# A change to a kernel

A Trainium2 kernel in raw Bass. Each change is traced through the code before it is run; then its result is given, and at the end why.

## The inputs

From the reference program:

~~~python
kernel_name = 'mk_adaln_d1_jaxref_r8_79fd5a'
_drawn_inputs = setup_inputs
def setup_inputs(seed: int=0):
    np.random.seed(seed)
    _w = jnp.asarray
    def _L0_attn_setup():
        import jax, jax.numpy as jnp
        import numpy as np
        B, S, E = (2, 256, 128)
        H, W_SIZE = (16, 128)
        D = E // H
        key = jax.random.key(seed)
        ks = jax.random.split(key, 7)
        std = 1.0 / np.sqrt(E)
        return {'x': jax.random.normal(ks[0], (B, S, E), dtype=jnp.float32), 'Wq': jax.random.normal(ks[1], (E, E), dtype=jnp.float32) * std, 'bq': jax.random.normal(ks[2], (E,), dtype=jnp.float32) * std, 'Wk': jax.random.normal(ks[3], (E, E), dtype=jnp.float32) * std, 'bk': jax.random.normal(ks[4], (E,), dtype=jnp.float32) * std, 'Wv': jax.random.normal(ks[5], (E, E), dtype=jnp.float32) * std, 'bv': jax.random.normal(ks[6], (E,), dtype=jnp.float32) * std}
    _L0_attn_in = _L0_attn_setup()
    def _L0_ffn_setup():
        import jax, jax.numpy as jnp
        import numpy as np
        D_MODEL = 128
        N_EXPERTS = 8
        TOP_K = 2
        FFN_HIDDEN = 4 * D_MODEL
        key = jax.random.key(seed)
        ks = jax.random.split(key, 6)
        def xavier(k, shape):
            fan_in, fan_out = (shape[-2], shape[-1])
            lim = jnp.sqrt(6.0 / (fan_in + fan_out))
            return jax.random.uniform(k, shape, jnp.float32, -lim, lim)
        x = jax.random.normal(ks[0], (4, 256, D_MODEL), jnp.float32)
        w_gate = xavier(ks[1], (N_EXPERTS, D_MODEL))
        W1 = xavier(ks[2], (N_EXPERTS, D_MODEL, FFN_HIDDEN))
        b1 = jnp.zeros((N_EXPERTS, FFN_HIDDEN), jnp.float32)
        W2 = xavier(ks[3], (N_EXPERTS, FFN_HIDDEN, D_MODEL))
        b2 = jnp.zeros((N_EXPERTS, D_MODEL), jnp.float32)
        return {'x': x, 'w_gate': w_gate, 'W1': W1, 'b1': b1, 'W2': W2, 'b2': b2}
    _L0_ffn_in = _L0_ffn_setup()
    _L0_c = _w((lambda *s: np.random.randn(*s).astype(np.float32) * 0.05)(32, 128))
    _L0_wmod = _w((lambda *s: np.random.randn(*s).astype(np.float32) * 0.05)(128, 6 * 128) * 128 ** (-0.5))
    _d = {'L0_attn_x': _L0_attn_in['x'], 'L0_attn_Wq': _L0_attn_in['Wq'], 'L0_attn_bq': _L0_attn_in['bq'], 'L0_attn_Wk': _L0_attn_in['Wk'], 'L0_attn_bk': _L0_attn_in['bk'], 'L0_attn_Wv': _L0_attn_in['Wv'], 'L0_attn_bv': _L0_attn_in['bv'], 'L0_ffn_w_gate': _L0_ffn_in['w_gate'], 'L0_ffn_W1': _L0_ffn_in['W1'], 'L0_ffn_b1': _L0_ffn_in['b1'], 'L0_ffn_W2': _L0_ffn_in['W2'], 'L0_ffn_b2': _L0_ffn_in['b2'], 'L0_c': _L0_c, 'L0_wmod': _L0_wmod}
    _x0 = _d['L0_attn_x']
    _d['L0_attn_x'] = jax.random.normal(jax.random.fold_in(jax.random.key(seed), 1), (32, 256, 128), dtype=_x0.dtype)
    del _x0
    return _d
def setup_inputs(seed=0):
    import zlib
    import numpy as np
    out = dict(_drawn_inputs(seed))
    spreads = {'L0_ffn_b1': (0.0, 0.764), 'L0_ffn_b2': (0.0, 0.611)}
    factors = {'L0_attn_bq': 8.0, 'L0_attn_bk': 8.0, 'L0_attn_bv': 8.0}
    for name, (base, spread) in spreads.items():
        noise = np.random.default_rng([zlib.crc32(name.encode()), seed]).standard_normal(out[name].shape)
        drawn = base * np.exp(spread * noise) if base else spread * noise
        out[name] = jnp.asarray(drawn.astype(out[name].dtype))
    for name, factor in factors.items():
        out[name] = (out[name] * factor).astype(out[name].dtype)
    return out
~~~

## The kernel

This version passes the check below. Parts that the changes do not touch are left out, as marked.

~~~python
from contextlib import ExitStack
import concourse.bass as bass
from concourse import mybir
P = 128
F32 = mybir.dt.float32
F32R = mybir.dt.float32r
BF16 = mybir.dt.bfloat16
I32 = mybir.dt.int32
ALU = mybir.AluOpType
ACT = mybir.ActivationFunctionType
AX_X = mybir.AxisListType.X
NB, S, E = 32, 256, 128
H, D = 16, 8
TOK = NB * S
WINDOW = 128
NBLK = S // WINDOW
HG = 4
GB = H // HG
CB = 2
CG = CB * GB
CT = CB * S
NT = CT // P
CHUNKS = NB // CB
GROUPS = CHUNKS * CG
R = S // H
C = S // R
CQ = C // 4
BODY = 2 * CG
BODIES = GROUPS // BODY
LAG = 15
SLOT = 32
SHIFT = 3 * D
NV = D + 1
EPS = 1e-5
MASKED = -1.0e30
U32 = mybir.dt.uint32
NE, TOPK = 8, 2
HID = 512
HC = HID // P
EXP = 2 * HID + HC + E
ROW = E + 2
TR = 256
REGION = TOK
STEPS = -(-(TOPK * TOK + NE * (TR - 1)) // (4 * TR)) * 4
SU = 4
TAB_STEPS = 20
POOL_SETUP = 31
FIN = 4
DVE_BIAS, DVE_SILU, DVE_WEIGHTS, DVE_MOD = 9, 21, 31, 51
def after(eng, sem, count):
    if not isinstance(count, int) or count > 0:
        eng.wait_ge(sem, count)
def live(i, n):
    return not isinstance(i, int) or 0 <= i < n
# ... lines 55 to 64 left out
NEWTON = 3
RSTD_STEPS = 3 + 3 * NEWTON
# ... lines 67 to 90 left out
def build(nc, x, wq, bq, wk, bk, wv, bv, w_gate, w1, b1, w2, b2, cond, wmod, out):
    with ExitStack() as ctx:
        def sb(name, shape, dt=F32):
            return ctx.enter_context(nc.sbuf_tensor(name, shape, dt))
        def passing(scope, name, shape, dt=F32):
            return scope.enter_context(nc.sbuf_tensor(name, shape, dt))
        def psum(name):
            return ctx.enter_context(nc.psum_tensor(name, [P, 512], F32))
        def sem(name):
            return ctx.enter_context(nc.semaphore(name))
        def dram(name, shape):
            return nc.dram_tensor(name, shape, F32, kind="Internal").ap()
        mod_rows = dram("mod_rows", [NB, 6, E])
# ... lines 104 to 110 left out
        pP = [psum("pPa"), psum("pPb")]
        pB = psum("pB")
        ident = sb("ident", [P, P])
# ... lines 114 to 117 left out
        row_id = sb("row_id", [P, 1], I32)
        row_bits = sb("row_bits", [P, 1], I32)
        low_mask = sb("low_mask", [P, 2])
        quad = sb("quad", [P, 1])
        bias_ind = sb("bias_ind", [P, 4, P], BF16)
        w_slot = sb("w_slot", [P, 2, C, SLOT])
        wvT = sb("wvT", [P, E])
        experts = sb("experts", [P, NE, EXP])
        bias_rep = experts[0:1, :, :].rearrange("o x n -> o (x n)")[:, 0:24 * 256].bitcast(BF16).rearrange(
            "o (r m) -> o r m", m=512)
        bias_lhs = sb("bias_lhs", [P, 2, CQ, P], BF16)
        bv_all = sb("bv_all", [P, E])
        scaleT = sb("scaleT", [P, 2, NB])
        shiftT = sb("shiftT", [P, 2, NB])
# ... lines 132 to 144 left out
        nshiftT = sb("nshiftT", [HG * NBLK, 2, P], F32R)
        with ExitStack() as setup:
            w_nat = passing(setup, "w_nat", [P, 3, E])
            bias_row = passing(setup, "bias_row", [1, 2, E])
            bias_rest = passing(setup, "bias_rest", [1, 2, E])
            bias_part = passing(setup, "bias_part", [1, 3, 2, E], BF16)
            c_in = passing(setup, "c_in", [P, E])
            c_exp = passing(setup, "c_exp", [P, E])
            siluT = passing(setup, "siluT", [P, NB])
# ... lines 154 to 181 left out
        wgT = sb("wgT", [P, NE])
# ... lines 183 to 236 left out
        s_ld = sem("s_ld")
        s_pool0 = sem("s_pool0")
        s_dve0 = sem("s_dve0")
        s_act0 = sem("s_act0")
        s_pe0 = sem("s_pe0")
        s_biasl = sem("s_biasl")
        s_mod = sem("s_mod")
        s_x = [sem("s_x0"), sem("s_x1")]
        s_stats = sem("s_stats")
# ... lines 246 to 254 left out
        s_q = sem("s_q")
        s_k = sem("s_k")
        s_v = sem("s_v")
        s_vst = sem("s_vst")
        s_vr = sem("s_vr")
# ... lines 260 to 285 left out
        s_ldx = sem("s_ldx")
# ... lines 287 to 332 left out
        s_fb = sem("s_fb")
        s_fc = sem("s_fc")
        s_fs = sem("s_fs")
        NLD = 8
        def hid_bank(r, c):
            bank = (pS1, pS2)[r][c // 2]
            return bank[:, (c % 2) * TR:(c % 2 + 1) * TR]
        def apart(eng, sem, count):
            if not isinstance(count, int):
                count = eng.to_reg(count)
                eng.wait_ge(s_ld, 16 * NLD)
            after(eng, sem, count)
        block = ctx.enter_context(nc.Block())
# ... lines 346 to 348 left out
        def rows_of(ap, i, n=1):
            return ap[bass.ds(i, n)]
        @block.sync
        def _(sp):
            for n, w in enumerate((wq, wk, wv)):
                sp.dma_start(w_nat[:, n, :], w).then_inc(s_ld, 16)
            for n, b in enumerate((bq, bk)):
                sp.dma_start(bias_row[0:1, n, :], b.rearrange("(o e) -> o e", o=1)).then_inc(s_ld, 16)
            sp.dma_start(bv_all[:, :], bv.rearrange("(o e) -> o e", o=1).to_broadcast([P, E])).then_inc(s_ld, 16)
            sp.wait_ge(s_pool0, 1)
            sp.dma_start(c_in[0:NB, :], cond).then_inc(s_ld, 16)
            sp.dma_start(wmod_sb[:, :, :], wmod.rearrange("k (m e) -> k m e", m=6)).then_inc(s_ld, 16)
            def load_x_at(t, par):
                apart(sp, s_xn, NT * (t - 1))
                sp.dma_start(x_in[:, par, :, :].rearrange("p (b k) e -> p b k e", b=CB),
                             rows_of(x_tok, CB * t, CB).rearrange("b p k e -> p b k e")).then_inc(s_x[par], 16)
            load_x_at(0, 0)
            load_x_at(1, 1)
            sp.wait_ge(s_pool0, 2)
            sp.wait_ge(s_dve0, DVE_BIAS)
            sp.dma_start(bias_lhs[0:12, :, :, :].rearrange("r n c m -> r n (c m)"),
                         bias_rep.rearrange("o (r n) m -> o r n m", n=2)).then_inc(s_biasl, 16)
            sp.wait_ge(s_biasl, 16)
            sp.dma_start(experts[:, :, 0:HID], w1.rearrange("x p n -> p x n")).then_inc(s_ldx, 16)
            for e in range(NE):
                sp.dma_start(experts[:, e, HID + HC:2 * HID + HC].rearrange("p (c d) -> p c d", c=HC),
                             w2[e].rearrange("(c p) d -> p c d", p=P)).then_inc(s_ldx, 16)
            sp.dma_start(experts[:, :, 2 * HID + HC:EXP],
                         b2.rearrange("(o x) d -> o x d", o=1).broadcast_to([P, NE, E])).then_inc(s_ldx, 16)
            sp.dma_start(b1_rows[:, :], b1.rearrange("x (c p) -> (x c) p", p=P)).then_inc(s_ldx, 16)
            sp.dma_start(wg_rows[:, :], w_gate).then_inc(s_ldx, 16)
            sp.wait_ge(s_dve0, DVE_MOD)
            sp.dma_start(mod_rows, mod_sb[:, :, :]).then_inc(s_mod, 16)
            sp.wait_ge(s_mod, 16)
            def store_v(u):
                apart(sp, s_v, u + 1)
                sp.dma_start(rows_of(v_rows, u).rearrange("o (a p) e -> p (o a) e", p=P),
                             v_tok[:, :, :]).then_inc(s_vst, 16)
# ... lines 387 to 395 left out
            def spread_q(u, par):
                apart(sp, s_q, CQ * (u + 1))
                apart(sp, s_s2, CG * HG * (u - 1))
                for h in range(HG):
                    rows = slice(SLOT * h, SLOT * h + SLOT)
                    sp.dma_start(q_diag[rows, par, :, h, :].bitcast(F32),
                                 q_pack[rows, :, :].bitcast(F32)).then_inc(s_qb, 16)
            store_v(0)
            load_v(0, 0)
            sp.wait_ge(s_pool0, 3)
            spread_q(0, 0)
            sp.wait_ge(s_pool0, POOL_SETUP)
            for e in range(NE):
                sp.dma_start(x_expert[e * REGION:e * REGION + TR].rearrange("(a p) w -> p a w", p=P),
                             pad_rows[:, :, :]).then_inc(s_pad, 16)
            def slot(it, g):
                G, T, s = BODY * it + g, 2 * it + g // CG, g % CG
                par = (g // CG) % 2
                if s == 2 and live(T + 2, CHUNKS):
                    load_x_at(T + 2, par)
                if live(G - 1, GROUPS):
                    apart(sp, s_tmcp, G)
                    gp = (g - 1) % BODY
                    for h in range(HG):
                        row = SLOT * h + SHIFT
                        sp.dma_start(
                            q_diag[row:row + 1, gp // CG, gp % CG, h, :].bitcast(F32).rearrange("o (k i) -> o k i", k=NBLK),
                            nshiftT[NBLK * h:NBLK * h + NBLK, (g - 1) % 2, :].bitcast(F32)).then_inc(s_m[(g - 1) % 2], 16)
                if s == 1 and live(T + 1, CHUNKS) and live(T, CHUNKS):
                    store_v(T + 1)
                if s == 4 and live(T + 1, CHUNKS) and live(T, CHUNKS):
                    load_v(T + 1, 1 - par)
                if s == 5 and live(T + 1, CHUNKS) and live(T, CHUNKS):
                    spread_q(T + 1, 1 - par)
                if g % GB == 2 and live(GB * it + g // GB - 2, NB):
                    B = GB * it + g // GB - 2
                    apart(sp, s_h2, B)
                    sp.dma_start(cs_all[:, :, :], rows_of(mod_rows, B)[:, 3:5, :].broadcast_to([P, 2, E])).then_inc(s_cs, 16)
                if g % GB == 1:
                    B = GB * it + g // GB
                    if live(B, NB):
                        apart(sp, s_fin, B - 1)
                        sp.dma_start(x_res[:, B_par(g), :, :],
                                     rows_of(x_tok, B).rearrange("b p k e -> p (b k) e")).then_inc(s_xr[B_par(g)], 16)
                        sp.dma_start(ga_all[:, B_par(g), :],
                                     rows_of(mod_rows, B)[:, 2, :].to_broadcast([P, E])).then_inc(s_xr[B_par(g)], 16)
                    if live(B - 2, NB):
                        apart(sp, s_fin, B - 1)
                        sp.dma_start(rows_of(x_mid_tok, B - 2).rearrange("b p k e -> p (b k) e"),
                                     x_new[:, B_par(g), :, :]).then_inc(s_st[B_par(g)], 16)
# ... lines 446 to 489 left out
        @block.gpsimd
        def _(pool):
            pool.memset(c_in[:, :], 0.0).then_inc(s_pool0, 1)
            pool.memset(bias_lhs[:, :, :, :], 0.0).then_inc(s_pool0, 1)
            pool.memset(q_diag[:, :, :, :, :].bitcast(F32).rearrange("p a g h i -> p (a g h i)"), 0.0).then_inc(s_pool0, 1)
            pool.memset(ident[:, :], 0.0).then_inc(s_pool0, 1)
            pool.memset(tri[:, :, :], 1.0).then_inc(s_pool0, 1)
            pool.memset(neg[:, :, :], 0.0).then_inc(s_pool0, 1)
            pool.memset(nfloor[:, :], 0.0).then_inc(s_pool0, 1)
            pool.memset(v_slot[:, :, :, :, :, :].rearrange("p a k g h d -> p (a k g h d)"), 0.0).then_inc(s_pool0, 1)
            pool.iota(row_id[:, :], pattern=[[0, 1]], base=0, channel_multiplier=1).then_inc(s_pool0, 1)
            pool.wait_ge(s_pool0, 9)
            pool.memset(v_slot[:, :, :, :, :, D:D + 1].rearrange("p a k g h d -> p (a k g h) d"), 1.0).then_inc(s_pool0, 1)
            pool.affine_select(out=ident[:, :], in_=ident[:, :], compare_op=ALU.not_equal, fill=1.0, base=0,
                               pattern=[[-1, P]], channel_multiplier=1).then_inc(s_pool0, 1)
            pool.affine_select(out=tri[:, 0, :], in_=tri[:, 0, :], compare_op=ALU.is_ge, fill=0.0, base=0,
                               pattern=[[-1, P]], channel_multiplier=1).then_inc(s_pool0, 1)
            pool.affine_select(out=tri[:, 1, :], in_=tri[:, 1, :], compare_op=ALU.is_ge, fill=0.0, base=-1,
                               pattern=[[1, P]], channel_multiplier=-1).then_inc(s_pool0, 1)
            pool.affine_select(out=neg[:, 0, :], in_=neg[:, 0, :], compare_op=ALU.is_gt, fill=MASKED, base=0,
                               pattern=[[-1, P]], channel_multiplier=1).then_inc(s_pool0, 1)
            pool.affine_select(out=neg[:, 1, :], in_=neg[:, 1, :], compare_op=ALU.is_ge, fill=MASKED, base=0,
                               pattern=[[1, P]], channel_multiplier=-1).then_inc(s_pool0, 1)
            pool.affine_select(out=nfloor[:, 1:2], in_=nfloor[:, 1:2], compare_op=ALU.not_equal, fill=-MASKED, base=0,
                               pattern=[[0, 1]], channel_multiplier=1).then_inc(s_pool0, 1)
# ... lines 515 to 532 left out
            def slot(it, g):
# ... lines 534 to 555 left out
                if g % GB == 3 and live(GB * it + g // GB - 1, NB):
                    B = GB * it + g // GB - 1
# ... lines 558 to 583 left out
                if g % GB == 0 and live(GB * it + g // GB - 2, NB):
                    B = GB * it + g // GB - 2
# ... lines 586 to 612 left out
        def _(dve):
            dve0 = [0]
            def step(ins):
                dve0[0] += 1
                ins.then_inc(s_dve0, 1)
                dve.wait_ge(s_dve0, dve0[0])
            dve.wait_ge(s_ld, 16 * NLD)
            step(dve.memset(bias_rep, 0.0))
            step(dve.tensor_scalar(bias_row[:, 0, :], bias_row[:, 0, :], float(D) ** -0.5, None, ALU.mult))
            step(dve.tensor_copy(bias_part[:, 0, :, :], bias_row[:, :, :]))
            step(dve.tensor_tensor(bias_rest[:, :, :], bias_row[:, :, :], bias_part[:, 0, :, :], ALU.subtract))
            step(dve.tensor_copy(bias_part[:, 1, :, :], bias_rest[:, :, :]))
            step(dve.tensor_tensor(bias_rest[:, :, :], bias_rest[:, :, :], bias_part[:, 1, :, :], ALU.subtract))
            step(dve.tensor_copy(bias_part[:, 2, :, :], bias_rest[:, :, :]))
            for a in range(3):
                for c in range(4):
                    for n in range(2):
                        for part in range(3):
                            for cq in range(CQ):
                                src = bias_part[:, a, n, (4 * cq + c) * D:(4 * cq + c + 1) * D]
                                dst = bias_rep[:, (a * 4 + c) * 2 + n, cq * P:(cq + 1) * P].rearrange("o (h m) -> o h m", h=HG)
                                last = dve.tensor_copy(dst[:, :, part * D:(part + 1) * D],
                                                       src.unsqueeze(1).broadcast_to([1, HG, D]))
            step(last)
            step(dve.memset(bias_rep.rearrange("o (r n) m -> o r n m", n=2)[:, 0:4, 1, :].rearrange(
                "o c (g m) -> o c g m", m=SLOT)[:, :, :, SHIFT:SHIFT + 1], 1.0))
            assert dve0[0] == DVE_BIAS
            dve.wait_ge(s_pool0, 9)
            step(dve.tensor_scalar(row_bits[:, :], row_id[:, :], 24, None, ALU.bitwise_and))
            step(dve.tensor_scalar(low_mask[:, 0:1], row_bits[:, :], 16.0, -1.0, ALU.is_equal, ALU.mult))
            step(dve.tensor_scalar(low_mask[:, 1:2], row_bits[:, :], 8.0, -1.0, ALU.is_equal, ALU.mult))
            step(dve.tensor_scalar(row_bits[:, :], row_id[:, :], 3, None, ALU.bitwise_and))
            step(dve.tensor_copy(quad[:, :], row_bits[:, :]))
            for c in range(4):
                step(dve.tensor_scalar(bias_ind[:, c, :], quad[:, 0:1].broadcast_to([P, P]), float(c), None, ALU.is_equal))
            dve.wait_ge(s_act0, 1)
            step(dve.tensor_scalar(c_exp[:, :], c_exp[:, :], 1.0, None, ALU.add))
            step(dve.reciprocal(c_exp[:, :], c_exp[:, :]))
            step(dve.tensor_tensor(c_in[:, :], c_in[:, :], c_exp[:, :], ALU.mult))
            assert dve0[0] == DVE_SILU
            dve.wait_ge(s_pe0, 1)
            for n in range(2):
                view = pP[0][:, n * P:(n + 1) * P].rearrange("p (c d) -> p c d", d=D)
                scale = float(D) ** -0.5 if n == 0 else 1.0
                step(dve.memset(w_slot[:, n, :, SHIFT:SLOT], 0.0))
                for part in range(3):
                    step(dve.tensor_scalar(w_slot[:, n, :, part * D:(part + 1) * D], view, scale, None, ALU.mult))
            step(dve.tensor_copy(wvT[:, :], pP[0][:, 2 * P:3 * P]))
            step(dve.tensor_copy(siluT[:, :], pP[0][:, 3 * P:3 * P + NB]))
            assert dve0[0] == DVE_WEIGHTS
            dve.wait_ge(s_pe0, 2)
            for half in range(2):
                step(dve.tensor_copy(mod_sb[:, 3 * half:3 * half + 3, :].rearrange("b m e -> b (m e)"),
                                     pP[half][0:NB, 0:3 * E]))
            for half in range(2):
                scale_m, gate_m = 3 * half + 1, 3 * half + 2
                step(dve.tensor_scalar(mod_sb[:, scale_m, :], mod_sb[:, scale_m, :], 1.0, None, ALU.add))
                step(dve.tensor_scalar(gate_sign[:, half, :], mod_sb[:, gate_m, :], 0.0, 2.0, ALU.is_ge, ALU.mult))
                step(dve.tensor_scalar(gate_sign[:, half, :], gate_sign[:, half, :], -1.0, None, ALU.add))
                step(dve.tensor_tensor(mod_sb[:, gate_m, :], mod_sb[:, gate_m, :], gate_sign[:, half, :], ALU.mult))
                step(dve.tensor_scalar(mod_sb[:, gate_m, :], mod_sb[:, gate_m, :], 0.25, None, ALU.max))
                step(dve.tensor_tensor(mod_sb[:, gate_m, :], mod_sb[:, gate_m, :], gate_sign[:, half, :], ALU.mult))
            for half in range(2):
                step(dve.tensor_copy(shiftT[:, half, :], pB[:, (2 * half) * NB:(2 * half + 1) * NB]))
                step(dve.tensor_scalar(scaleT[:, half, :], pB[:, (2 * half + 1) * NB:(2 * half + 2) * NB], 1.0, None, ALU.add))
            dve.wait_ge(s_pe0, 3)
            step(dve.tensor_copy(experts[:, :, HID:HID + HC], pP[0][:, 0:NE * HC].rearrange("p (x c) -> p x c", c=HC)))
            step(dve.tensor_copy(wgT[:, :], pP[0][:, NE * HC:NE * HC + NE]))
            assert dve0[0] == DVE_MOD
            def layer_stats(t, par, n):
                dve.wait_ge(s_x[par], 16 * (n + 1))
                after(dve, s_aggr, NT * t)
                for a in range(NT):
                    dve.bn_stats(stats[:, a, :], x_in[:, par, a, :]).then_inc(s_stats, 1)
# ... lines 687 to 701 left out
            def layer_terms(t, par, n):
                layer_stats(t, par, n)
                layer_mean(t)
                layer_guess(t)
                for k in range(NEWTON):
                    layer_newton(t, k)
                layer_offset(t)
            def values(u):
                dve.wait_ge(s_pB, (CQ + 1) * u + 1)
                after(dve, s_vst, 16 * u)
                dve.tensor_tensor(v_tok[:, :, :], pP[1][:, :].rearrange("p (a e) -> p a e", a=NT),
                                  bv_all[:, :].unsqueeze(1).broadcast_to([P, NT, E]), ALU.add).then_inc(s_v, 1)
            def pack(u, n, i, par):
                if n == 0:
                    dve.wait_ge(s_rq, CQ * u + i + 1)
                    if i == 0:
                        after(dve, s_qb, 16 * HG * u)
                    dst = q_pack[:, :, :]
                else:
                    dve.wait_ge(s_rk, CQ * u + i + 1)
                    if i == 0:
                        after(dve, s_s2, CG * HG * (u - 1))
                    dst = k_pack[:, par, :, :]
                dst = dst.rearrange("p g i -> p (g i)").rearrange("p (n c) -> p c n", c=C)[:, 4 * i:4 * i + 4, :]
                dve.scalar_tensor_tensor(out=dst, in0=rounded[:, n, :, :].bitcast(F32), scalar=low_mask[:, n:n + 1],
                                         in1=pP[n][:, :].rearrange("p (c n) -> p c n", c=4),
                                         op0=ALU.mult, op1=ALU.add).then_inc(s_q if n == 0 else s_k, 1)
# ... lines 729 to 795 left out
            def gates(B, b):
                dve.wait_ge(s_ginv, B + 1)
                dve.tensor_tensor(h2_rows[:, b, :, :, E + 1].rearrange("p e k -> p k e"), top_exp[:, :, 0:TOPK],
                                  gate_inv[:, :].unsqueeze(2).broadcast_to([P, NBLK, TOPK]), ALU.mult).then_inc(s_gate, 1)
            dve.wait_ge(s_pool0, POOL_SETUP)
            layer_terms(0, 0, 0)
            values(0)
            for i in range(CQ):
                pack(0, 0, i, 0)
                pack(0, 1, i, 0)
            layer_terms(1, 1, 0)
            def slot(it, g):
                G, T, s = BODY * it + g, 2 * it + g // CG, g % CG
                par = (g // CG) % 2
                prep = live(T + 1, CHUNKS) and live(T, CHUNKS)
                def maxima(h):
                    dve.wait_ge(s_s1, HG * G + h + 1)
                    dve.tensor_reduce(row_max[:, g % 2, h, :], pS1[h % 2][:, :].rearrange("p (k j) -> p k j", k=NBLK),
                                      AX_X, ALU.max).then_inc(s_red, 1)
                B, j = GB * it + g // GB, g % GB
                b = (g // GB) % 2
# ... lines 817 to 922 left out
            assert tab[0] == TAB_STEPS
            dve.wait_ge(s_pv, GROUPS)
            dve.wait_ge(s_mk, NB)
            dve.wait_ge(s_ldx, 16 * (NE + 4))
            def weights(st, r):
                e = dve.value_load(table[0:1, 1, bass.ds(st, 1)], min_val=0, max_val=NE - 1)
                after(dve, s_y, st - SU + 1)
                after(dve, s_ysum, st - SU + 1)
                dve.tensor_copy(w_ring[:, r, :], experts[:, bass.ds(e, 1), :].rearrange("p o n -> p (o n)")).then_inc(s_w, 1)
            def turned(st, r, x):
                dve.wait_ge(s_xt, st + 1)
                dve.tensor_copy(xsT[:, r, :], pB[:, 0:TR]).then_inc(s_xtc, 1)
                after(dve, s_ysc, 16 * NBLK * (st - SU + 1))
                dve.tensor_copy(dest[:, x, :], xs[:, x, :, E]).then_inc(s_dest, 1)
# ... lines 937 to 967 left out
        def _(act):
            act.wait_ge(s_ld, 16 * NLD)
            act.activation(c_exp[:, :], c_in[:, :], ACT.Exp, scale=-1.0).then_inc(s_act0, 1)
            def modulate(u):
                act.wait_ge(s_pA, (CQ + 1) * u + 1)
                after(act, s_pB, (CQ + 1) * u)
                for b in range(CB):
                    act.activation(hT[:, b * S:(b + 1) * S], pP[0][:, b * S:(b + 1) * S], ACT.Identity,
                                   scale=scaleT[:, 0, bass.ds(CB * u + b, 1)],
                                   bias=shiftT[:, 0, bass.ds(CB * u + b, 1)]).then_inc(s_hT, 1)
            def round_piece(u, n, i):
                act.wait_ge(s_pB if n else s_pA, (CQ + 1) * u + 2 + i)
                act.activation(rounded[:, n, :, :].rearrange("p c n -> p (c n)"), pP[n][:, :],
                               ACT.Copy).then_inc(s_rk if n else s_rq, 1)
            def normalise(t, par):
                act.wait_ge(s_off, t + 1)
                after(act, s_pA, (CQ + 1) * (t - 1) + 1)
                for a in range(NT):
                    act.activation(xn[:, a, :], x_in[:, par, a, :], ACT.Identity, scale=rstd[:, a:a + 1],
                                   bias=mean_off[:, a:a + 1]).then_inc(s_xn, 1)
            normalise(0, 0)
            act.wait_ge(s_dve0, DVE_MOD)
            modulate(0)
            for i in range(CQ):
                round_piece(0, 0, i)
                round_piece(0, 1, i)
            normalise(1, 1)
            def slot(it, g):
                G, T, s = BODY * it + g, 2 * it + g // CG, g % CG
                par = (g // CG) % 2
# ... lines 998 to 1061 left out
            def expert_step(it, u):
# ... lines 1063 to 1071 left out
                if live(st - 1, STEPS):
# ... lines 1073 to 1075 left out
                    for k in range(NBLK):
                        act.activation(y_out[:, q, k, :], y_sum[:, q, k, :], ACT.Copy,
                                       scale=xs[:, (u - 1) % SU, k, E + 1:E + 2]).then_inc(s_yout, 1)
            over_steps(act, expert_step)
        @block.tensor
        def _(pe):
            pe.wait_ge(s_pool0, 17)
            pe.wait_ge(s_dve0, DVE_SILU)
            for n in range(3):
                pe.transpose(pP[0][:, n * P:(n + 1) * P], w_nat[:, n, :], ident[:, :])
            pe.transpose(pP[0][:, 3 * P:4 * P], c_in[:, :], ident[:, :]).then_inc(s_pe0, 1)
            pe.wait_ge(s_dve0, DVE_WEIGHTS)
            for half in range(2):
                pe.matmul(pP[half][0:NB, 0:3 * E], siluT[:, :], wmod_sb[:, 3 * half:3 * half + 3, :].rearrange("k m e -> k (m e)"),
                          start=True, stop=True)
            for half in range(2):
                for m in range(2):
                    last = pe.matmul(pB[:, (2 * half + m) * NB:(2 * half + m + 1) * NB], wmod_sb[:, 3 * half + m, :],
                                     siluT[:, :], start=True, stop=True)
            last.then_inc(s_pe0, 1)
            pe.wait_ge(s_dve0, DVE_MOD - 2)
            pe.wait_ge(s_ldx, 16 * (NE + 4))
            pe.transpose(pP[0][:, 0:NE * HC], b1_rows[:, :], ident[0:NE * HC, 0:NE * HC])
            pe.transpose(pP[0][:, NE * HC:NE * HC + NE], wg_rows[:, :], ident[0:NE, 0:NE]).then_inc(s_pe0, 1)
            pe.wait_ge(s_dve0, DVE_MOD)
            def tokens(u):
                pe.wait_ge(s_xn, NT * (u + 1))
                after(pe, s_q, CQ * u)
                for a in range(NT):
                    last = pe.transpose(pP[0][:, a * P:(a + 1) * P], xn[:, a, :], ident[:, :])
                last.then_inc(s_pA, 1)
            def values(u):
                pe.wait_ge(s_hT, CB * (u + 1))
                after(pe, s_k, CQ * u)
                for a in range(NT):
                    last = pe.matmul(pP[1][:, a * P:(a + 1) * P], hT[:, a * P:(a + 1) * P], wvT[:, :], start=True, stop=True)
                last.then_inc(s_pB, 1)
            def project(u, n, i):
                if n == 0:
                    pe.wait_ge(s_hT, CB * (u + 1))
                    after(pe, s_q, CQ * u + i)
                else:
                    pe.wait_ge(s_v, u + 1)
                    after(pe, s_k, CQ * u + i)
                pe.matmul(pP[n][:, :], bias_lhs[:, n, i, :], bias_ind[:, :, :].rearrange("p c n -> p (c n)"),
                          start=True, stop=False, skip_group_check=True)
                heads = hT[:, :].rearrange("p (g h r) -> p h g r", h=HG, r=R)
                for c in range(4):
                    for h in range(HG):
                        last = pe.matmul(pP[n][SLOT * h:SLOT * h + SLOT, c * P:(c + 1) * P].rearrange("p (g r) -> p g r", r=R),
                                         w_slot[:, n, 4 * i + c, :], heads[:, h], start=False, stop=(c == 3),
                                         skip_group_check=True)
                last.then_inc(s_pB if n else s_pA, 1)
            tokens(0)
            values(0)
            for i in range(CQ):
                project(0, 0, i)
                project(0, 1, i)
            def slot(it, g):
                G, T, s = BODY * it + g, 2 * it + g // CG, g % CG
                B, j = GB * it + g // GB, g % GB
                par = (g // CG) % 2
# ... lines 1138 to 1289 left out
_INS = ["L0_attn_x", "L0_attn_Wq", "L0_attn_bq", "L0_attn_Wk", "L0_attn_bk", "L0_attn_Wv", "L0_attn_bv",
        "L0_ffn_w_gate", "L0_ffn_W1", "L0_ffn_b1", "L0_ffn_W2", "L0_ffn_b2", "L0_c", "L0_wmod"]
_OUTS = [((NB, S, E), "float32")]
def kernel(**inputs):
# ... lines 1294 to 1299 left out
    for name in _INS:
        a = _np.ascontiguousarray(inputs[name])
        arrays[f"in_{name}_dram"] = a
        args.append(nc.dram_tensor(f"in_{name}_dram", a.shape, _mybir.dt.from_np(a.dtype), kind="ExternalInput").ap())
    for i, (shape, dtype) in enumerate(_OUTS):
        dt = _mybir.dt.from_np(_np.dtype(dtype))
        args.append(nc.dram_tensor(f"out_{i}_dram", shape, dt, kind="ExternalOutput").ap())
# ... lines 1307 to 1310 left out
~~~

## The check

Each version is built for the chip and then run in the instruction-level simulator with its race detector on. The run must end, and the outputs must be finite and agree with the reference within bounds. A version can fail by a data race, a semaphore race, a deadlock, NaN or inf, wrong values, a read of memory that it has not written, or a refusal by the build. The simulator fills memory that was never written with NaN and refuses most reads of bytes that still belong to an earlier tile. The race detector takes semaphore waits and drains, with what follows from them, as order. Queue order serves between TensorE's matmuls and transposes, except in the row-tile case below; on another engine it does not order a compute instruction's write after an earlier compute instruction's read, whatever the distance. It also counts as data races, when nothing orders them, two engines on one PSUM bank and 32-partition quadrant, reads included; two matmuls from different row tiles of one tiling mode into one bank and quadrant; and two Pool instructions in which different Q7 cores both read or both write the same 16 partitions, the cores being counted from each operand's start partition. A wait on an engine's compute instruction covers its earlier compute instructions. Most reads of SBUF or PSUM bytes last written under another tensor's name are refused, padding included.

## Change 1, to the kernel above

~~~diff
--- before.py
+++ after.py
@@ -46,7 +46,7 @@
 TAB_STEPS = 20
 POOL_SETUP = 31
 FIN = 4
-DVE_BIAS, DVE_SILU, DVE_WEIGHTS, DVE_MOD = 9, 21, 31, 51
+DVE_SILU, DVE_WEIGHTS, DVE_MOD, DVE_COLUMNS, DVE_BIAS, DVE_ROWS, DVE_LATE = 3, 13, 15, 19, 48, 54, 56
 def after(eng, sem, count):
     if not isinstance(count, int) or count > 0:
         eng.wait_ge(sem, count)
@@ -123,8 +123,6 @@
         w_slot = sb("w_slot", [P, 2, C, SLOT])
         wvT = sb("wvT", [P, E])
         experts = sb("experts", [P, NE, EXP])
-        bias_rep = experts[0:1, :, :].rearrange("o x n -> o (x n)")[:, 0:24 * 256].bitcast(BF16).rearrange(
-            "o (r m) -> o r m", m=512)
         bias_lhs = sb("bias_lhs", [P, 2, CQ, P], BF16)
         bv_all = sb("bv_all", [P, E])
         scaleT = sb("scaleT", [P, 2, NB])
@@ -145,9 +143,12 @@
         nshiftT = sb("nshiftT", [HG * NBLK, 2, P], F32R)
         with ExitStack() as setup:
             w_nat = passing(setup, "w_nat", [P, 3, E])
-            bias_row = passing(setup, "bias_row", [1, 2, E])
-            bias_rest = passing(setup, "bias_rest", [1, 2, E])
-            bias_part = passing(setup, "bias_part", [1, 3, 2, E], BF16)
+            bias_row = passing(setup, "bias_row", [3 * 4, 2, CQ, D])
+            bias_rest = passing(setup, "bias_rest", [3 * 4, 2, CQ, D])
+            bias_part = passing(setup, "bias_part", [3 * 4, 3, 2, CQ, D], BF16)
+            bias_mine = passing(setup, "bias_mine", [3 * 4, 3, 2, CQ, D], BF16)
+            part_row = passing(setup, "part_row", [P, 3])
+            bias_bits = passing(setup, "bias_bits", [P, 1], I32)
             c_in = passing(setup, "c_in", [P, E])
             c_exp = passing(setup, "c_exp", [P, E])
             siluT = passing(setup, "siluT", [P, NB])
@@ -239,7 +240,7 @@
         s_dve0 = sem("s_dve0")
         s_act0 = sem("s_act0")
         s_pe0 = sem("s_pe0")
-        s_biasl = sem("s_biasl")
+        s_bias = sem("s_bias")
         s_mod = sem("s_mod")
         s_x = [sem("s_x0"), sem("s_x1")]
         s_stats = sem("s_stats")
@@ -333,7 +334,7 @@
         s_fb = sem("s_fb")
         s_fc = sem("s_fc")
         s_fs = sem("s_fs")
-        NLD = 8
+        NLD = 6
         def hid_bank(r, c):
             bank = (pS1, pS2)[r][c // 2]
             return bank[:, (c % 2) * TR:(c % 2 + 1) * TR]
@@ -352,8 +353,6 @@
         def _(sp):
             for n, w in enumerate((wq, wk, wv)):
                 sp.dma_start(w_nat[:, n, :], w).then_inc(s_ld, 16)
-            for n, b in enumerate((bq, bk)):
-                sp.dma_start(bias_row[0:1, n, :], b.rearrange("(o e) -> o e", o=1)).then_inc(s_ld, 16)
             sp.dma_start(bv_all[:, :], bv.rearrange("(o e) -> o e", o=1).to_broadcast([P, E])).then_inc(s_ld, 16)
             sp.wait_ge(s_pool0, 1)
             sp.dma_start(c_in[0:NB, :], cond).then_inc(s_ld, 16)
@@ -364,22 +363,10 @@
                              rows_of(x_tok, CB * t, CB).rearrange("b p k e -> p b k e")).then_inc(s_x[par], 16)
             load_x_at(0, 0)
             load_x_at(1, 1)
-            sp.wait_ge(s_pool0, 2)
-            sp.wait_ge(s_dve0, DVE_BIAS)
-            sp.dma_start(bias_lhs[0:12, :, :, :].rearrange("r n c m -> r n (c m)"),
-                         bias_rep.rearrange("o (r n) m -> o r n m", n=2)).then_inc(s_biasl, 16)
-            sp.wait_ge(s_biasl, 16)
-            sp.dma_start(experts[:, :, 0:HID], w1.rearrange("x p n -> p x n")).then_inc(s_ldx, 16)
-            for e in range(NE):
-                sp.dma_start(experts[:, e, HID + HC:2 * HID + HC].rearrange("p (c d) -> p c d", c=HC),
-                             w2[e].rearrange("(c p) d -> p c d", p=P)).then_inc(s_ldx, 16)
-            sp.dma_start(experts[:, :, 2 * HID + HC:EXP],
-                         b2.rearrange("(o x) d -> o x d", o=1).broadcast_to([P, NE, E])).then_inc(s_ldx, 16)
-            sp.dma_start(b1_rows[:, :], b1.rearrange("x (c p) -> (x c) p", p=P)).then_inc(s_ldx, 16)
-            sp.dma_start(wg_rows[:, :], w_gate).then_inc(s_ldx, 16)
-            sp.wait_ge(s_dve0, DVE_MOD)
-            sp.dma_start(mod_rows, mod_sb[:, :, :]).then_inc(s_mod, 16)
-            sp.wait_ge(s_mod, 16)
+            for n, b in enumerate((bq, bk)):
+                for a in range(3):
+                    sp.dma_start(bias_row[4 * a:4 * a + 4, n, :, :],
+                                 b.rearrange("(q c d) -> c q d", c=4, d=D)).then_inc(s_bias, 16)
             def store_v(u):
                 apart(sp, s_v, u + 1)
                 sp.dma_start(rows_of(v_rows, u).rearrange("o (a p) e -> p (o a) e", p=P),
@@ -402,8 +389,19 @@
                                  q_pack[rows, :, :].bitcast(F32)).then_inc(s_qb, 16)
             store_v(0)
             load_v(0, 0)
-            sp.wait_ge(s_pool0, 3)
+            sp.wait_ge(s_pool0, 6)
             spread_q(0, 0)
+            sp.wait_ge(s_dve0, DVE_ROWS)
+            sp.dma_start(mod_rows, mod_sb[:, :, :]).then_inc(s_mod, 16)
+            sp.wait_ge(s_mod, 16)
+            sp.dma_start(experts[:, :, 0:HID], w1.rearrange("x p n -> p x n")).then_inc(s_ldx, 16)
+            for e in range(NE):
+                sp.dma_start(experts[:, e, HID + HC:2 * HID + HC].rearrange("p (c d) -> p c d", c=HC),
+                             w2[e].rearrange("(c p) d -> p c d", p=P)).then_inc(s_ldx, 16)
+            sp.dma_start(experts[:, :, 2 * HID + HC:EXP],
+                         b2.rearrange("(o x) d -> o x d", o=1).broadcast_to([P, NE, E])).then_inc(s_ldx, 16)
+            sp.dma_start(b1_rows[:, :], b1.rearrange("x (c p) -> (x c) p", p=P)).then_inc(s_ldx, 16)
+            sp.dma_start(wg_rows[:, :], w_gate).then_inc(s_ldx, 16)
             sp.wait_ge(s_pool0, POOL_SETUP)
             for e in range(NE):
                 sp.dma_start(x_expert[e * REGION:e * REGION + TR].rearrange("(a p) w -> p a w", p=P),
@@ -490,18 +488,19 @@
         @block.gpsimd
         def _(pool):
             pool.memset(c_in[:, :], 0.0).then_inc(s_pool0, 1)
+            pool.memset(ident[:, :], 0.0).then_inc(s_pool0, 1)
+            pool.iota(row_id[:, :], pattern=[[0, 1]], base=0, channel_multiplier=1).then_inc(s_pool0, 1)
+            pool.wait_ge(s_pool0, 3)
+            pool.affine_select(out=ident[:, :], in_=ident[:, :], compare_op=ALU.not_equal, fill=1.0, base=0,
+                               pattern=[[-1, P]], channel_multiplier=1).then_inc(s_pool0, 1)
             pool.memset(bias_lhs[:, :, :, :], 0.0).then_inc(s_pool0, 1)
             pool.memset(q_diag[:, :, :, :, :].bitcast(F32).rearrange("p a g h i -> p (a g h i)"), 0.0).then_inc(s_pool0, 1)
-            pool.memset(ident[:, :], 0.0).then_inc(s_pool0, 1)
             pool.memset(tri[:, :, :], 1.0).then_inc(s_pool0, 1)
             pool.memset(neg[:, :, :], 0.0).then_inc(s_pool0, 1)
             pool.memset(nfloor[:, :], 0.0).then_inc(s_pool0, 1)
             pool.memset(v_slot[:, :, :, :, :, :].rearrange("p a k g h d -> p (a k g h d)"), 0.0).then_inc(s_pool0, 1)
-            pool.iota(row_id[:, :], pattern=[[0, 1]], base=0, channel_multiplier=1).then_inc(s_pool0, 1)
-            pool.wait_ge(s_pool0, 9)
+            pool.wait_ge(s_pool0, 10)
             pool.memset(v_slot[:, :, :, :, :, D:D + 1].rearrange("p a k g h d -> p (a k g h) d"), 1.0).then_inc(s_pool0, 1)
-            pool.affine_select(out=ident[:, :], in_=ident[:, :], compare_op=ALU.not_equal, fill=1.0, base=0,
-                               pattern=[[-1, P]], channel_multiplier=1).then_inc(s_pool0, 1)
             pool.affine_select(out=tri[:, 0, :], in_=tri[:, 0, :], compare_op=ALU.is_ge, fill=0.0, base=0,
                                pattern=[[-1, P]], channel_multiplier=1).then_inc(s_pool0, 1)
             pool.affine_select(out=tri[:, 1, :], in_=tri[:, 1, :], compare_op=ALU.is_ge, fill=0.0, base=-1,
@@ -616,69 +615,15 @@
                 dve0[0] += 1
                 ins.then_inc(s_dve0, 1)
                 dve.wait_ge(s_dve0, dve0[0])
+            def free_step(ins):
+                dve0[0] += 1
+                ins.then_inc(s_dve0, 1)
             dve.wait_ge(s_ld, 16 * NLD)
-            step(dve.memset(bias_rep, 0.0))
-            step(dve.tensor_scalar(bias_row[:, 0, :], bias_row[:, 0, :], float(D) ** -0.5, None, ALU.mult))
-            step(dve.tensor_copy(bias_part[:, 0, :, :], bias_row[:, :, :]))
-            step(dve.tensor_tensor(bias_rest[:, :, :], bias_row[:, :, :], bias_part[:, 0, :, :], ALU.subtract))
-            step(dve.tensor_copy(bias_part[:, 1, :, :], bias_rest[:, :, :]))
-            step(dve.tensor_tensor(bias_rest[:, :, :], bias_rest[:, :, :], bias_part[:, 1, :, :], ALU.subtract))
-            step(dve.tensor_copy(bias_part[:, 2, :, :], bias_rest[:, :, :]))
-            for a in range(3):
-                for c in range(4):
-                    for n in range(2):
-                        for part in range(3):
-                            for cq in range(CQ):
-                                src = bias_part[:, a, n, (4 * cq + c) * D:(4 * cq + c + 1) * D]
-                                dst = bias_rep[:, (a * 4 + c) * 2 + n, cq * P:(cq + 1) * P].rearrange("o (h m) -> o h m", h=HG)
-                                last = dve.tensor_copy(dst[:, :, part * D:(part + 1) * D],
-                                                       src.unsqueeze(1).broadcast_to([1, HG, D]))
-            step(last)
-            step(dve.memset(bias_rep.rearrange("o (r n) m -> o r n m", n=2)[:, 0:4, 1, :].rearrange(
-                "o c (g m) -> o c g m", m=SLOT)[:, :, :, SHIFT:SHIFT + 1], 1.0))
-            assert dve0[0] == DVE_BIAS
-            dve.wait_ge(s_pool0, 9)
-            step(dve.tensor_scalar(row_bits[:, :], row_id[:, :], 24, None, ALU.bitwise_and))
-            step(dve.tensor_scalar(low_mask[:, 0:1], row_bits[:, :], 16.0, -1.0, ALU.is_equal, ALU.mult))
-            step(dve.tensor_scalar(low_mask[:, 1:2], row_bits[:, :], 8.0, -1.0, ALU.is_equal, ALU.mult))
-            step(dve.tensor_scalar(row_bits[:, :], row_id[:, :], 3, None, ALU.bitwise_and))
-            step(dve.tensor_copy(quad[:, :], row_bits[:, :]))
-            for c in range(4):
-                step(dve.tensor_scalar(bias_ind[:, c, :], quad[:, 0:1].broadcast_to([P, P]), float(c), None, ALU.is_equal))
             dve.wait_ge(s_act0, 1)
             step(dve.tensor_scalar(c_exp[:, :], c_exp[:, :], 1.0, None, ALU.add))
             step(dve.reciprocal(c_exp[:, :], c_exp[:, :]))
             step(dve.tensor_tensor(c_in[:, :], c_in[:, :], c_exp[:, :], ALU.mult))
             assert dve0[0] == DVE_SILU
-            dve.wait_ge(s_pe0, 1)
-            for n in range(2):
-                view = pP[0][:, n * P:(n + 1) * P].rearrange("p (c d) -> p c d", d=D)
-                scale = float(D) ** -0.5 if n == 0 else 1.0
-                step(dve.memset(w_slot[:, n, :, SHIFT:SLOT], 0.0))
-                for part in range(3):
-                    step(dve.tensor_scalar(w_slot[:, n, :, part * D:(part + 1) * D], view, scale, None, ALU.mult))
-            step(dve.tensor_copy(wvT[:, :], pP[0][:, 2 * P:3 * P]))
-            step(dve.tensor_copy(siluT[:, :], pP[0][:, 3 * P:3 * P + NB]))
-            assert dve0[0] == DVE_WEIGHTS
-            dve.wait_ge(s_pe0, 2)
-            for half in range(2):
-                step(dve.tensor_copy(mod_sb[:, 3 * half:3 * half + 3, :].rearrange("b m e -> b (m e)"),
-                                     pP[half][0:NB, 0:3 * E]))
-            for half in range(2):
-                scale_m, gate_m = 3 * half + 1, 3 * half + 2
-                step(dve.tensor_scalar(mod_sb[:, scale_m, :], mod_sb[:, scale_m, :], 1.0, None, ALU.add))
-                step(dve.tensor_scalar(gate_sign[:, half, :], mod_sb[:, gate_m, :], 0.0, 2.0, ALU.is_ge, ALU.mult))
-                step(dve.tensor_scalar(gate_sign[:, half, :], gate_sign[:, half, :], -1.0, None, ALU.add))
-                step(dve.tensor_tensor(mod_sb[:, gate_m, :], mod_sb[:, gate_m, :], gate_sign[:, half, :], ALU.mult))
-                step(dve.tensor_scalar(mod_sb[:, gate_m, :], mod_sb[:, gate_m, :], 0.25, None, ALU.max))
-                step(dve.tensor_tensor(mod_sb[:, gate_m, :], mod_sb[:, gate_m, :], gate_sign[:, half, :], ALU.mult))
-            for half in range(2):
-                step(dve.tensor_copy(shiftT[:, half, :], pB[:, (2 * half) * NB:(2 * half + 1) * NB]))
-                step(dve.tensor_scalar(scaleT[:, half, :], pB[:, (2 * half + 1) * NB:(2 * half + 2) * NB], 1.0, None, ALU.add))
-            dve.wait_ge(s_pe0, 3)
-            step(dve.tensor_copy(experts[:, :, HID:HID + HC], pP[0][:, 0:NE * HC].rearrange("p (x c) -> p x c", c=HC)))
-            step(dve.tensor_copy(wgT[:, :], pP[0][:, NE * HC:NE * HC + NE]))
-            assert dve0[0] == DVE_MOD
             def layer_stats(t, par, n):
                 dve.wait_ge(s_x[par], 16 * (n + 1))
                 after(dve, s_aggr, NT * t)
@@ -797,13 +742,76 @@
                 dve.wait_ge(s_ginv, B + 1)
                 dve.tensor_tensor(h2_rows[:, b, :, :, E + 1].rearrange("p e k -> p k e"), top_exp[:, :, 0:TOPK],
                                   gate_inv[:, :].unsqueeze(2).broadcast_to([P, NBLK, TOPK]), ALU.mult).then_inc(s_gate, 1)
-            dve.wait_ge(s_pool0, POOL_SETUP)
             layer_terms(0, 0, 0)
+            dve.wait_ge(s_pe0, 1)
+            free_step(dve.tensor_copy(siluT[:, :], pP[0][:, 3 * P:3 * P + NB]))
+            for n in range(2):
+                view = pP[0][:, n * P:(n + 1) * P].rearrange("p (c d) -> p c d", d=D)
+                scale = float(D) ** -0.5 if n == 0 else 1.0
+                free_step(dve.memset(w_slot[:, n, :, SHIFT:SLOT], 0.0))
+                for part in range(3):
+                    free_step(dve.tensor_scalar(w_slot[:, n, :, part * D:(part + 1) * D], view, scale, None, ALU.mult))
+            step(dve.tensor_copy(wvT[:, :], pP[0][:, 2 * P:3 * P]))
+            assert dve0[0] == DVE_WEIGHTS
+            dve.wait_ge(s_pe0, 2)
+            for half in range(2):
+                free_step(dve.tensor_copy(mod_sb[:, 3 * half:3 * half + 3, :].rearrange("b m e -> b (m e)"),
+                                          pP[half][0:NB, 0:3 * E]))
+            assert dve0[0] == DVE_MOD
+            for half in range(2):
+                free_step(dve.tensor_copy(shiftT[:, half, :], pB[:, (2 * half) * NB:(2 * half + 1) * NB]))
+                free_step(dve.tensor_scalar(scaleT[:, half, :], pB[:, (2 * half + 1) * NB:(2 * half + 2) * NB], 1.0, None, ALU.add))
+            dve.wait_ge(s_dve0, DVE_COLUMNS)
+            assert dve0[0] == DVE_COLUMNS
+            dve.wait_ge(s_pool0, 5)
+            free_step(dve.tensor_scalar(row_bits[:, :], row_id[:, :], 24, None, ALU.bitwise_and))
+            step(dve.tensor_scalar(bias_bits[:, :], row_id[:, :], 12, None, ALU.bitwise_and))
+            free_step(dve.tensor_scalar(low_mask[:, 0:1], row_bits[:, :], 16.0, -1.0, ALU.is_equal, ALU.mult))
+            free_step(dve.tensor_scalar(low_mask[:, 1:2], row_bits[:, :], 8.0, -1.0, ALU.is_equal, ALU.mult))
+            for part in range(3):
+                free_step(dve.tensor_scalar(part_row[:, part:part + 1], bias_bits[:, :], float(4 * part), None, ALU.is_equal))
+            dve.wait_ge(s_bias, 16 * 6)
+            step(dve.tensor_scalar(bias_row[:, 0, :, :], bias_row[:, 0, :, :], float(D) ** -0.5, None, ALU.mult))
+            step(dve.tensor_copy(bias_part[:, 0, :, :, :], bias_row[:, :, :, :]))
+            step(dve.tensor_tensor(bias_rest[:, :, :, :], bias_row[:, :, :, :], bias_part[:, 0, :, :, :], ALU.subtract))
+            step(dve.tensor_copy(bias_part[:, 1, :, :, :], bias_rest[:, :, :, :]))
+            step(dve.tensor_tensor(bias_rest[:, :, :, :], bias_rest[:, :, :, :], bias_part[:, 1, :, :, :], ALU.subtract))
+            step(dve.tensor_copy(bias_part[:, 2, :, :, :], bias_rest[:, :, :, :]))
+            step(dve.tensor_scalar(bias_mine[:, 0, :, :, :], bias_part[:, 0, :, :, :], part_row[0:12, 0:1], None, ALU.mult))
+            for part in range(1, 3):
+                step(dve.scalar_tensor_tensor(out=bias_mine[:, part, :, :, :], in0=bias_part[:, part, :, :, :],
+                                              scalar=part_row[0:12, part:part + 1], in1=bias_mine[:, part - 1, :, :, :],
+                                              op0=ALU.mult, op1=ALU.add))
+            for n in range(2):
+                for part in range(3):
+                    dst = bias_lhs[0:12, n, :, :].rearrange("r q (h m) -> r q h m", h=HG)[:, :, :, part * D:(part + 1) * D]
+                    free_step(dve.tensor_copy(dst, bias_mine[:, 2, n, :, :].unsqueeze(2).broadcast_to([12, CQ, HG, D])))
+            free_step(dve.memset(bias_lhs[0:4, 1, :, :].rearrange("r q (h m) -> r (q h) m", h=HG)[:, :, SHIFT:SHIFT + 1], 1.0))
+            step(dve.tensor_scalar(row_bits[:, :], row_id[:, :], 3, None, ALU.bitwise_and))
+            step(dve.tensor_copy(quad[:, :], row_bits[:, :]))
+            for c in range(4):
+                free_step(dve.tensor_scalar(bias_ind[:, c, :], quad[:, 0:1].broadcast_to([P, P]), float(c), None, ALU.is_equal))
+            assert dve0[0] == DVE_BIAS, dve0[0]
             values(0)
             for i in range(CQ):
                 pack(0, 0, i, 0)
                 pack(0, 1, i, 0)
             layer_terms(1, 1, 0)
+            dve.wait_ge(s_dve0, DVE_BIAS)
+            rows = mod_sb[:, :, :].rearrange("b (l m) e -> b l m e", m=3)
+            scales, held = rows[:, :, 1, :], rows[:, :, 2, :]
+            free_step(dve.tensor_scalar(scales, scales, 1.0, None, ALU.add))
+            step(dve.tensor_scalar(gate_sign[:, :, :], held, 0.0, 2.0, ALU.is_ge, ALU.mult))
+            step(dve.tensor_scalar(gate_sign[:, :, :], gate_sign[:, :, :], -1.0, None, ALU.add))
+            step(dve.tensor_tensor(held, held, gate_sign[:, :, :], ALU.mult))
+            step(dve.tensor_scalar(held, held, 0.25, None, ALU.max))
+            step(dve.tensor_tensor(held, held, gate_sign[:, :, :], ALU.mult))
+            assert dve0[0] == DVE_ROWS
+            dve.wait_ge(s_pe0, 3)
+            step(dve.tensor_copy(experts[:, :, HID:HID + HC], pP[0][:, 0:NE * HC].rearrange("p (x c) -> p x c", c=HC)))
+            step(dve.tensor_copy(wgT[:, :], pP[0][:, NE * HC:NE * HC + NE]))
+            assert dve0[0] == DVE_LATE
+            dve.wait_ge(s_pool0, POOL_SETUP)
             def slot(it, g):
                 G, T, s = BODY * it + g, 2 * it + g // CG, g % CG
                 par = (g // CG) % 2
@@ -986,12 +994,12 @@
                     act.activation(xn[:, a, :], x_in[:, par, a, :], ACT.Identity, scale=rstd[:, a:a + 1],
                                    bias=mean_off[:, a:a + 1]).then_inc(s_xn, 1)
             normalise(0, 0)
-            act.wait_ge(s_dve0, DVE_MOD)
+            act.wait_ge(s_dve0, DVE_COLUMNS)
             modulate(0)
+            normalise(1, 1)
             for i in range(CQ):
                 round_piece(0, 0, i)
                 round_piece(0, 1, i)
-            normalise(1, 1)
             def slot(it, g):
                 G, T, s = BODY * it + g, 2 * it + g // CG, g % CG
                 par = (g // CG) % 2
@@ -1079,7 +1087,7 @@
             over_steps(act, expert_step)
         @block.tensor
         def _(pe):
-            pe.wait_ge(s_pool0, 17)
+            pe.wait_ge(s_pool0, 4)
             pe.wait_ge(s_dve0, DVE_SILU)
             for n in range(3):
                 pe.transpose(pP[0][:, n * P:(n + 1) * P], w_nat[:, n, :], ident[:, :])
@@ -1093,11 +1101,7 @@
                     last = pe.matmul(pB[:, (2 * half + m) * NB:(2 * half + m + 1) * NB], wmod_sb[:, 3 * half + m, :],
                                      siluT[:, :], start=True, stop=True)
             last.then_inc(s_pe0, 1)
-            pe.wait_ge(s_dve0, DVE_MOD - 2)
-            pe.wait_ge(s_ldx, 16 * (NE + 4))
-            pe.transpose(pP[0][:, 0:NE * HC], b1_rows[:, :], ident[0:NE * HC, 0:NE * HC])
-            pe.transpose(pP[0][:, NE * HC:NE * HC + NE], wg_rows[:, :], ident[0:NE, 0:NE]).then_inc(s_pe0, 1)
-            pe.wait_ge(s_dve0, DVE_MOD)
+            pe.wait_ge(s_dve0, DVE_COLUMNS)
             def tokens(u):
                 pe.wait_ge(s_xn, NT * (u + 1))
                 after(pe, s_q, CQ * u)
@@ -1128,9 +1132,16 @@
                 last.then_inc(s_pB if n else s_pA, 1)
             tokens(0)
             values(0)
+            pe.wait_ge(s_dve0, DVE_BIAS)
             for i in range(CQ):
                 project(0, 0, i)
                 project(0, 1, i)
+            pe.wait_ge(s_ldx, 16 * (NE + 4))
+            pe.wait_ge(s_q, CQ)
+            pe.transpose(pP[0][:, 0:NE * HC], b1_rows[:, :], ident[0:NE * HC, 0:NE * HC])
+            pe.transpose(pP[0][:, NE * HC:NE * HC + NE], wg_rows[:, :], ident[0:NE, 0:NE]).then_inc(s_pe0, 1)
+            pe.wait_ge(s_dve0, DVE_LATE)
+            pe.wait_ge(s_pool0, 17)
             def slot(it, g):
                 G, T, s = BODY * it + g, 2 * it + g // CG, g % CG
                 B, j = GB * it + g // GB, g % GB
~~~

### Trace

1. The hunks, in order.
 - Constants: `DVE_*` are renumbered, with new `DVE_COLUMNS`, `DVE_ROWS`, `DVE_LATE`.
 - `bias_rep` (a view of `experts`) goes. `bias_row`, `bias_rest` and `bias_part` become 12-partition tensors. `bias_mine`, `part_row` and `bias_bits` are added.
 - `s_biasl` becomes `s_bias`, and `NLD` goes from 8 to 6.
 - SP: six bias DMAs follow the x loads. The `mod_rows` store and the expert loads move after `spread_q(0, 0)`, behind `DVE_ROWS`. The wait before `spread_q` becomes `s_pool0` 6.
 - Pool: `ident`, `row_id` and the ident select come first; the waits become 3 and 10.
 - DVE: setup is reordered around `layer_terms(0)`, `values(0)`, the packs and `layer_terms(1)`. Many steps lose their own wait (`free_step`), and the `POOL_SETUP` wait moves to the end.
 - ACT: it waits for `DVE_COLUMNS`, and `normalise(1, 1)` moves ahead of the `round_piece` loop.
 - PE: it waits for `s_pool0` 4, then COLUMNS; a `DVE_BIAS` wait is added before the projections; the b1/gate transposes move after them.

2. Do the DVE counts agree with the constants? SILU is 3. Then siluT 1, 2×(1+3) for `w_slot`, and `wvT` 1 give 13. Two `mod_sb` copies give 15, and four column steps give 19. Next come row_bits, bias_bits, two low_mask and three part_row: 26. Six splitting steps give 32, three `bias_mine` steps 35, six copies 41, one memset 42, row_bits and quad 44, four bias_ind 48. Six row steps give 54 and two late copies 56. Every assert holds.

3. `s_ld`: three weights, `bv_all`, `c_in` and `wmod_sb` make 6, so 96 is reached. The biases add 2×3 DMAs to `s_bias`, and `dve.wait_ge(s_bias, 16 * 6)` asks for the full total, as the Trainium skill (DMA: Bandwidth & Descriptors) requires before data may be taken as landed. Both counts close.

4. Pool: c_in 1, ident 2, row_id 3, wait 3, ident select 4, bias_lhs 5, q_diag 6, tri 7, neg 8, nfloor 9, v_slot 10, wait 10. The ones column is 11, the four tri/neg selects 12 to 15, and the nfloor select 16. So PE's 4 covers `ident`, DVE's 5 covers `row_id` and the zeroing of `bias_lhs`, and SP's 6 covers `q_diag`. The later numbering is unchanged.

5. Does the new bias layout give the old values? The DMA source `(q c d) -> c q d` puts b[(4q+c)·8+d] in row 4a+c. `part_row[p, a]` is 1 where p & 12 equals 4a, so row 4a+c of `bias_mine[:, 2]` holds split part a. Row 5, for example, takes part 1 with c = 1. Only zeros are added, so bf16 loses nothing. The copies fill columns 0 to 23 of each 32 and the memset column 24 for rows 0 to 3, matching the removed code. All compute operands start at partition 0 with at most three free dimensions. Values agree.

6. Is any `free_step` result read before a wait? `row_bits` (20) is covered by the wait at 21. `part_row` (24 to 26) is covered by the wait at 27, before its first use at 33. `siluT` and `w_slot` are covered by 13, and the columns by `dve.wait_ge(s_dve0, DVE_COLUMNS)`. Rewriting `row_bits` at 43 follows waits covering the low_mask reads. The Trainium skill (VectorE: DVE Perf Modes) says the DRAIN does not make a same-engine read-after-write safe, so these waits are the needed order, and they are present.

7. PSUM in setup: PE rewrites `pP[0]` after 13, when the transposes have been read. `tokens(0)` follows COLUMNS (19), by which DVE has finished with `pP[0]`, `pP[1]` and `pB`. The moved b1 transposes wait for `s_q` at CQ, so every q pack has released `pP[0]`. These orders close.

8. Left out: `layer_mean`, `layer_guess`, `layer_offset`, and the setup tensors between `siluT` and `wgT`. Whether a later tensor shares bytes with `mod_sb`, or an early layer step needs a late Pool constant, cannot be settled from the printed lines.

9. ACT's new order, followed with numbers. `normalise(0, 0)` executes `act.wait_ge(s_off, t + 1)`, that is 1, supplied by DVE's `layer_terms(0, 0, 0)`. Then come the wait for 19 and `modulate(0)`, which waits for `s_pA` 1 from `tokens(0)`. `tokens(0)` waits for `s_xn` 4, already given. So `s_hT` reaches 2 and ACT goes on.

10. Next on ACT is `normalise(1, 1)`, which waits for `s_off` 2. Who raises it to 2? On DVE the remaining order is the bias steps, `values(0)`, then
 `for i in range(CQ): pack(0, 0, i, 0); pack(0, 1, i, 0)`,
 then `layer_terms(1, 1, 0)`. `layer_offset` is left out, but `normalise(t)` waits for t+1 and chunks 0 and 1 get one `layer_terms` call each. `mean_off` and `rstd` have no parity index, so a second increment in chunk 0 would release `normalise(1)` on chunk 0's terms. One increment per call is what the printed waits express, so the second belongs to `layer_terms(1, 1, 0)`.

11. Can DVE get there? `values(0)` needs `s_pB` 1, which PE gives after `s_hT` 2. Then `pack(0, 0, 0, 0)` executes `dve.wait_ge(s_rq, CQ * u + i + 1)`, that is `s_rq` 1. The only printed increment of `s_rq` is in ACT's `round_piece`: `.then_inc(s_rk if n else s_rq, 1)`. The first such call, `round_piece(0, 0, 0)`, now stands after `normalise(1, 1)` on ACT's stream.

12. Does anything break the ring? ACT waits for `s_off` 2 before any `round_piece`; DVE waits for `s_rq` 1 before `layer_terms(1)`. PE completes `project(0, 0, 0)` and `project(0, 1, 0)`, then stops at `after(pe, s_q, 1)` in `project(0, 0, 1)`, which only a pack raises. SP stops at `spread_q(0, 0)` on `s_q` 4. None of them can raise `s_off` or `s_rq`. The old order ran all `round_piece` calls first, so the packs finished and `layer_terms(1)` followed; moving one ACT line without its DVE counterpart closed the cycle.

13. The remaining places come after the stall: row steps, `mod_rows`, expert loads, b1 transposes and `DVE_LATE` sit behind the packs or `s_q`. The bias rewrite and the counts show no earlier fault. The ACT/DVE cycle does not depend on timing. A race through a hidden overlay would be possible but is unsupported. The forecast is a hang, with ACT at `s_off` 2 and DVE at `s_rq` 1.

Verdict before the run: it deadlocks (chance of passing: 4 in 100).

### Result

The version failed with a data race.

~~~text
RaceCondition: Single-core race (core 0)
WRITE(v_slot) without proper synchronization with prior op WRITE(v_slot) which is Pool instruction #15, but this WRITE is only synchronized with Pool instructions through #10. The current op is SDMA packets on HWDGE queue of SP (qSPDynamicHW) engines 0,1,2,3,4,5,6,7,8,9,10,11,12,13,14,15 (#15 on engine 0).
Prior Instruction I-1092 :  PL Memset out=[dt.float32@v_slot_set:[[4096, 128], [1, 4096]]] mode=Const constant=0  update:S[s_pool0]++1
Current Instruction I-70 :  SP DMACopy wait:S[s_vst]>=16 out=[dt.float32@v_slot_set:[[4096, 128], [32, 32], [1, 8]]] in=[dt.float32@v_rows_set:[[8, 128], [2048, 32], [1, 8]]] queue=qSPDynamicHW mode=Copy oob_is_err=True cce_op=AluOpType.bypass single_packet=False ant_dge_precooked=True  update:S[s_vr]+=16
~~~

## Trying a fix

The message names two writes of `v_slot`: SP's DMA I-70, which waits for `s_vst` 16 and is issued by `load_v(0, 0)`, and Pool's zeroing memset I-1092, Pool instruction #15, covered only through #10. That memset gives `s_pool0` 10. Before the change SP reached `load_v` behind `DVE_MOD`, hence behind PE's wait for 17. Now `store_v(0)` brings only the DVE wait for 5, and SP's wait for 6 stands after the load. A late memset could erase loaded values. A wait for 11 before `load_v(0, 0)` orders the zeroing and the ones column, and also covers `q_diag` at 6. Separately, steps 10 to 12 hold: `normalise(1, 1)` waits for `s_off` 2 ahead of the `round_piece` calls that DVE's packs need. That ACT line returns behind the loop.

~~~diff
--- before.py
+++ after.py
@@ -389,6 +389,6 @@
                                  q_pack[rows, :, :].bitcast(F32)).then_inc(s_qb, 16)
             store_v(0)
+            sp.wait_ge(s_pool0, 11)
             load_v(0, 0)
-            sp.wait_ge(s_pool0, 6)
             spread_q(0, 0)
             sp.wait_ge(s_dve0, DVE_ROWS)
@@ -997,8 +997,8 @@
             act.wait_ge(s_dve0, DVE_COLUMNS)
             modulate(0)
-            normalise(1, 1)
             for i in range(CQ):
                 round_piece(0, 0, i)
                 round_piece(0, 1, i)
+            normalise(1, 1)
             def slot(it, g):
                 G, T, s = BODY * it + g, 2 * it + g // CG, g % CG
~~~

Count 11 includes the memset at 10, and Pool reaches it without waiting for SP, so the first load is ordered and no cycle arises. With rounding first, `s_rq` and `s_rk` release the packs, then `layer_terms(1, 1, 0)` supplies `s_off` 2. No count or space total changes. The remaining risk is the late use of `mod_sb`, `gate_sign` and the b1 rows, whose bytes a left-out tensor may share, and an unprinted reader of a Pool constant. A pass is likely. Chance of passing: 82 in 100.

The patched version passed the check.

The pass confirms that the two hunks together suffice; neither was run alone, and the patched version was not run on a chip. The wait cures the race at its source. Count 10 would cover the zeroing; 11 also orders the ones column, which is other bytes. The second hunk takes back ACT's early `normalise(1, 1)`. Moving DVE's `layer_terms(1, 1, 0)` ahead of the packs might break the cycle as well, but that rests on left-out lines.

## Why change 1 failed

A DMA that overwrites a buffer's initial fill needs an order after that fill. In the passing kernel DVE's `POOL_SETUP` wait before `values(0)` also gave that order, through `s_v`.

The second rule is that engines must not wait for increments that stand behind each other's waits. Since `layer_offset` is left out, that cycle is likely, not shown.

A chip would be exposed to the race too. The Trainium skill's architecture page says engines run in parallel and synchronise only through semaphores, so the zeros could land on loaded V. No run shows that timing.

The trace in hindsight. Step 4 counted `v_slot` as increment 10, then for SP checked only that "SP's 6 covers `q_diag`". It never asked who next writes `v_slot`, nor what the moved `POOL_SETUP` wait had protected. Step 12 followed SP to `spread_q(0, 0)` and did not examine what `load_v(0, 0)` overwrites on the way.

The cycle of steps 9 to 12 is likely a real second fault. It was not run to a stall: the failing run stopped at the race, and the patched version has `normalise(1, 1)` behind the `round_piece` loop again. Step 13's ranking was false: `load_v(0, 0)` needs only `s_v` 1 and the store, which `values(0)` releases before the stall, so the race is met first.

To carry over. When a setup wait is moved later on one engine, list every instruction and DMA on the other engines and queues whose order after the setup writes may have come through that wait, and recount what its remaining waits cover. Do this even after a later deadlock has been found.
